# A change to a kernel

A Trainium2 kernel in raw Bass. Each change is traced through the code before it is run; then its result is given, and at the end why.

## The inputs

From the reference program:

~~~python
kernel_name = 'mk_xattn_ffn_d1_seqx_r2_7a18c0'
~~~

The reference program's inputs, by name, type and shape:

~~~text
x: float32 [16, 512, 512]
ctx_1024: float32 [16, 77, 512]
mask_Bx1xSxS2_ik0: int32 [16, 1, 512, 77]
L0_xattn_w_q: float32 [512, 512]
L0_xattn_b_q: float32 [512]
L0_xattn_w_k: float32 [512, 512]
L0_xattn_b_k: float32 [512]
L0_xattn_w_v: float32 [512, 512]
L0_xattn_b_v: float32 [512]
L0_xattn_w_out: float32 [512, 512]
L0_xattn_b_out: float32 [512]
L0_ffn_ln_gamma: float32 [512]
L0_ffn_ln_beta: float32 [512]
L0_ffn_fc1_q: int32 [512, 2048]
L0_ffn_fc1_scales: float32 [4, 2048]
L0_ffn_fc1_bias: float32 [2048]
L0_ffn_fc2_q: int32 [2048, 512]
L0_ffn_fc2_scales: float32 [16, 512]
L0_ffn_fc2_bias: float32 [512]
~~~

## The kernel

This version passes the check below. Parts that the changes do not touch are left out, as marked.

~~~python
from contextlib import ExitStack
import concourse.bass as bass
from concourse import mybir
F32 = mybir.dt.float32
F32R = mybir.dt.float32r
I32 = mybir.dt.int32
# ... lines 7 to 12 stand in the diff
BATCH, SEQ, DM = 16, 512, 512
KEYS = 77
HEADS, DK = 16, 32
FF = 2048
EPS = 1e-5
ZERO_POINT = 128.0
# ... lines 19 to 21 left out
KT = DM // P
HG = P // DK
GK = HG * KEYS
NF = FF // P
CUTS = (0, 103, 206, GK)
CTX = BATCH * KEYS
CHUNK_B = 4
CHUNK = CHUNK_B * KEYS
LAST = BATCH - 1
# ... lines 31 to 39 left out
def wait(eng, sem, value):
    if isinstance(value, int) and value <= 0:
        return
    eng.wait_ge(sem, value)
def by_parity(b, par):
    return b - par if par else b
def one(ap, b):
    return ap[b:b + 1] if isinstance(b, int) else ap[bass.ds(b, 1)]
def keys_and_values(nc, outer, ctxT, wT, b_k, b_v, k_dram, v_dram, w_q, w_o, k_diag, v_diag):
    ROWS = [(r, min(P, CTX - r)) for r in range(0, CTX, P)]
    NR = len(ROWS)
    NC = BATCH // CHUNK_B
    with ExitStack() as ctx:
        def sb(name, shape, dt=F32):
            return ctx.enter_context(nc.sbuf_tensor(name, shape, dt))
        def sem(name):
            return ctx.enter_context(nc.semaphore(name))
# ... lines 57 to 66 left out
        bank = [ctx.enter_context(nc.psum_tensor(f"kv_bank{i}", [P, 512], F32)) for i in range(4)]
        split_to = [w_k, w_v, w_q, w_o]
        factor = [1.0, 1.0, SCALE, 1.0]
        w_in = [sem(f"w_in{i}") for i in range(4)]
        c_in = [sem(f"ctx_in{i}") for i in range(NC)]
        bias_in = sem("kv_bias_in")
        w_hi, w_lo = sem("kv_w_hi"), sem("kv_w_lo")
        c_hi, c_lo = sem("ctx_hi"), sem("ctx_lo")
        full = sem("kv_full")
        k_hi, k_lo = sem("k_hi"), sem("k_lo")
        v_sum, v_hi, v_lo = sem("v_sum"), sem("v_hi"), sem("v_lo")
        k_kept = [sem(f"k_kept{i}") for i in range(2)]
        v_kept = [sem(f"v_kept{i}") for i in range(2)]
        block = ctx.enter_context(nc.Block())
        NK = NC * KT
        @block.sync
        def _(sp):
# ... lines 84 to 95 left out
            for c in range(2, NC):
                sp.wait_ge(c_lo, c - 1)
# ... lines 98 to 101 left out
            for n in range(NK):
                c, g = n // KT, n % KT
                sp.wait_ge(k_lo, n + 1)
                for part in (HI, LO):
                    sp.dma_start(
                        k_dram[c * CHUNK_B:(c + 1) * CHUNK_B, :, part, g, :].rearrange("b p k -> p b k").bitcast(F32),
                        k_out[n % 2][:, part, :].rearrange("p (b k) -> p b k", k=KEYS).bitcast(F32),
# ... lines 109 to 122 left out
        def _(act):
            def hi_w(i):
                act.wait_ge(w_in[i], 16)
                nc.scalar.activation(split_to[i][:, HI, :, :], raw[i % 2][:, :, :], ACT.Copy,
                                     scale=factor[i]).then_inc(w_hi, 1)
            def hi_ctx(c):
                act.wait_ge(c_in[c], 16)
                nc.scalar.activation(ctx_s[:, HI, :, c * CHUNK:(c + 1) * CHUNK], ctx_raw[c % 2][:, :, :],
                                     ACT.Copy).then_inc(c_hi, 1)
# ... lines 132 to 147 left out
            for r, (row, rows) in enumerate(ROWS):
# ... lines 149 to 151 left out
                nc.scalar.activation(v_out[r % 2][0:rows, HI, :], v32[r % 2][0:rows, :], ACT.Copy).then_inc(v_hi, 1)
        @block.vector
        def _(dve):
            def lo_w(i):
                dve.wait_ge(w_hi, i + 1)
                nc.vector.scalar_tensor_tensor(
                    out=split_to[i][:, LO, :, :], in0=raw[i % 2][:, :, :], scalar=factor[i],
                    in1=split_to[i][:, HI, :, :].bitcast(F32), op0=ALU.mult, op1=ALU.subtract).then_inc(w_lo, 1)
            def lo_ctx(c):
                dve.wait_ge(c_hi, c + 1)
                cols = slice(c * CHUNK, (c + 1) * CHUNK)
                nc.vector.tensor_tensor(ctx_s[:, LO, :, cols], ctx_raw[c % 2][:, :, :],
                                        ctx_s[:, HI, :, cols].bitcast(F32), ALU.subtract).then_inc(c_lo, 1)
# ... lines 165 to 170 left out
            for n in range(NK):
                g = n % KT
                dve.wait_ge(k_hi, n + 1)
                nc.vector.scalar_tensor_tensor(
                    out=k_out[n % 2][:, LO, :], in0=bank[n % 4][:, 0:CHUNK], scalar=bk[:, g:g + 1],
                    in1=k_out[n % 2][:, HI, :].bitcast(F32), op0=ALU.add, op1=ALU.subtract).then_inc(k_lo, 1)
                if n in (4, 8):
                    lo_w(1 + n // 4)
            def lo_v(r):
                rows = ROWS[r][1]
                dve.wait_ge(v_hi, r + 1)
                nc.vector.tensor_tensor(v_out[r % 2][0:rows, LO, :], v32[r % 2][0:rows, :],
                                        v_out[r % 2][0:rows, HI, :].bitcast(F32), ALU.subtract).then_inc(v_lo, 1)
            for r, (row, rows) in enumerate(ROWS):
                dve.wait_ge(full, NK + r + 1)
                wait(dve, v_lo, r - 1)
                nc.vector.tensor_tensor(v32[r % 2][0:rows, :], bank[(NK + r) % 4][0:rows, :], bv[0:rows, :],
                                        ALU.add).then_inc(v_sum, 1)
# ... lines 189 to 192 left out
        def _(pe):
            for n in range(NK):
# ... lines 195 to 197 left out
                if g == 0:
                    pe.wait_ge(c_lo, c + 1)
                if n >= 4:
                    pe.wait_ge(k_lo, n - 3)
                for i, (s, m) in enumerate(PASSES):
                    for k in range(KT):
                        mm = nc.tensor.matmul(bank[n % 4][:, 0:CHUNK], w_k[:, s, k, g * P:(g + 1) * P],
                                              ctx_s[:, m, k, c * CHUNK:(c + 1) * CHUNK],
                                              start=(i == 0 and k == 0), stop=(i == 2 and k == KT - 1))
                mm.then_inc(full, 1)
            pe.wait_ge(w_lo, 2)
            for r, (row, rows) in enumerate(ROWS):
# ... lines 210 to 213 left out
                for i, (s, m) in enumerate(PASSES):
                    for k in range(KT):
                        mm = nc.tensor.matmul(bank[(NK + r) % 4][0:rows, :], ctx_s[:, s, k, row:row + rows],
                                              w_v[:, m, k, :],
                                              start=(i == 0 and k == 0), stop=(i == 2 and k == KT - 1))
                mm.then_inc(full, 1)
# ... lines 220 to 241 left out
def attention(nc, x, mask, b_q, b_o, ident_dram, k_dram, v_dram, x2_dram, w_q, w_o, k_diag, v_diag):
    with ExitStack() as ctx:
        def sb(name, shape, dt=F32):
            return ctx.enter_context(nc.sbuf_tensor(name, shape, dt))
        def sem(name):
            return ctx.enter_context(nc.semaphore(name))
# ... lines 248 to 271 left out
        score = ctx.enter_context(nc.psum_tensor("score", [P, TT, 512], F32))
        work = [ctx.enter_context(nc.psum_tensor(f"work{i}", [P, 512], F32)) for i in range(2)]
        tbank = [ctx.enter_context(nc.psum_tensor(f"tbank{i}", [P, 512], F32)) for i in range(2)]
        const_in = sem("const_in")
        x_in = sem("x_in")
        mask_in, k_in, v_in = ([sem(f"{n}{i}") for i in range(2)] for n in ("mask_in", "k_in", "v_in"))
        res_in = [sem(f"res_in{t}") for t in range(TT)]
        x2_out = [sem(f"x2_out{t}") for t in range(TT)]
        half_set, ln_own, var_done, rstd_done, ln_done, xn_done = (
            sem(n) for n in ("half_set", "ln_own", "var_done", "rstd_done", "ln_done", "xn_done"))
        bias_done, res_ready = sem("bias_done"), sem("res_ready")
        work_full, work_free = sem("work_full"), sem("work_free")
        t_full, t_hi, t_lo = sem("t_full"), sem("t_hi"), sem("t_lo")
        x_hi, q_hi, a_hi = sem("x_hi"), sem("q_hi"), sem("a_hi")
        score_full, masked, peaked, bq_done = (sem(n) for n in ("score_full", "masked", "peaked", "bq_done"))
        exp_done, totalled, inverted, normed = (sem(n) for n in ("exp_done", "totalled", "inverted", "normed"))
        block = ctx.enter_context(nc.Block())
        def run(eng, start, body, end):
            start()
            body(0, 0)
            body(1, 1)
            with eng.Fori(1, BATCH // 2 - 1) as pair:
                body(pair * 2, 0)
                body(pair * 2 + 1, 1)
            body(BATCH - 2, 0)
            body(LAST, 1)
            end()
        def exists(b):
            return not isinstance(b, int) or 0 <= b < BATCH
        @block.sync
        def _(sp):
# ... lines 303 to 342 left out
            def start():
                load_x(0)
                sp.dma_start(ident[:, :], ident_dram).then_inc(const_in, 16)
                sp.dma_start(bq_in[:, :], b_q).then_inc(const_in, 16)
                sp.dma_start(bo[:, :], b_o.partition_broadcast(P)).then_inc(const_in, 16)
                load_mask(0, 0)
                load_k(0, 0)
                load_x(1)
                load_k(1, 1)
                load_mask(1, 1)
                load_v(0, 0)
            def body(b, par):
                load_res(b - 1, 0)
                load_x(b + 2)
                load_res(b - 1, 1)
                load_res(b - 1, 2)
                load_k(b + 2, par)
                store_x2(b - 2, 3)
                load_v(b + 1, 1 - par)
                load_res(b - 1, 3)
                load_mask(b + 2, par)
                for t in range(3):
                    store_x2(b - 1, t)
            def end():
                store_x2(LAST - 1, 3)
                for t in range(TT):
                    load_res(LAST, t)
                for t in range(TT):
                    store_x2(LAST, t)
                for t in range(TT):
                    sp.wait_ge(x2_out[t], 16 * BATCH)
            run(sp, start, body, end)
        @block.gpsimd
        def _(pool):
# ... lines 377 to 393 left out
            def start():
                nc.gpsimd.memset(minus_half[:, :], -0.5).then_inc(half_set, 1)
                pool.wait_ge(half_set, 1)
                finish_ln(0)
                finish_ln(1)
                norm(0, 0)
                pool.wait_ge(const_in, 48)
            def body(b, par):
                norm(b, 1)
                add_bo(b - 1, 0)
                norm(b, 2)
                add_bo(b - 1, 1)
                norm(b, 3)
                finish_ln(b + 2)
                add_bo(b - 1, 2)
                norm(b + 1, 0)
                add_bo(b - 1, 3)
            def end():
                for t in range(TT):
                    add_bo(LAST, t)
            run(pool, start, body, end)
        @block.scalar
        def _(act):
# ... lines 417 to 422 left out
            def x_his(b, k):
                if exists(b):
# ... lines 425 to 427 left out
                    nc.scalar.activation(xT[:, HI, k, :], tbank[bank_of(f"A{k}", b)][:, :],
                                         ACT.Copy).then_inc(x_hi, 1)
# ... lines 430 to 435 left out
            def t_his(b, g, t):
# ... lines 437 to 443 left out
                nc.scalar.activation(pT[0:n, g % 2, HI, t, :], tbank[bank_of(f"T{g}{t}", b)][0:n, :],
                                     ACT.Copy).then_inc(t_hi, 1)
            def exps(b, g, t):
                if exists(b):
                    if t == 0:
                        act.wait_ge(peaked, b * KT + (g + 1))
# ... lines 450 to 455 left out
            def a_his(b, par, g):
                if exists(b):
# ... lines 458 to 460 left out
                    nc.scalar.activation(aT[:, par, HI, g, :], work[bank_of(f"V{g}", b)][:, :],
                                         ACT.Copy).then_inc(a_hi, 1)
            def start():
                make_xn(0, range(TT))
                for k in range(KT):
                    x_his(0, k)
                act.wait_ge(bq_done, 1)
                for g in range(KT):
                    q_his(0, g)
                make_xn(1, range(TT))
                for t in range(TT):
                    exps(0, 0, t)
                for k in range(KT):
                    x_his(1, k)
                for t in range(TT):
                    exps(0, 1, t)
            def body(b, par):
                for g in range(KT):
                    eb, eg = (b, g + 2) if g < 2 else (b + 1, g - 2)
                    t_his(b, g, 0)
                    t_his(b, g, 1)
                    exps(eb, eg, 0)
                    exps(eb, eg, 1)
                    t_his(b, g, 2)
                    exps(eb, eg, 2)
                    q_his(b + 1, g)
                    if g == 2:
                        make_xn(b + 2, (0, 1))
                    exps(eb, eg, 3)
                    if g == 2:
                        make_xn(b + 2, (2, 3))
                    if g == 3:
                        for k in range(KT):
                            x_his(b + 2, k)
                    if g == 0:
                        a_his(b - 1, 1 - par, 3)
                    else:
                        a_his(b, par, g - 1)
            def end():
                a_his(LAST, 1, 3)
            run(act, start, body, end)
        @block.vector
        def _(dve):
# ... lines 504 to 510 left out
            def layernorm(b):
                if exists(b):
# ... lines 513 to 517 left out
                    nc.vector.tensor_scalar(var_eps[:, :], mv[:, :, 1], EPS, None, ALU.add).then_inc(var_done, 1)
# ... lines 519 to 524 left out
            def x_los(b, k):
                if exists(b):
                    dve.wait_ge(x_hi, b * KT + (k + 1))
                    nc.vector.tensor_tensor(xT[:, LO, k, :], tbank[bank_of(f"A{k}", b)][:, :],
                                            xT[:, HI, k, :].bitcast(F32), ALU.subtract).then_inc(t_lo, 1)
            def q_los(b, g):
                if exists(b):
                    dve.wait_ge(q_hi, b * KT + (g + 1))
                    nc.vector.scalar_tensor_tensor(
                        out=qT[:, g % 2, LO, :], in0=work[bank_of(f"Q{g}", b)][:, :], scalar=bq[:, g:g + 1],
                        in1=qT[:, g % 2, HI, :].bitcast(F32), op0=ALU.add, op1=ALU.subtract).then_inc(work_free, 1)
            def t_los(b, g, t):
                n = CUTS[t + 1] - CUTS[t]
                dve.wait_ge(t_hi, (b * KT + g) * 3 + (t + 1))
                nc.vector.tensor_tensor(pT[0:n, g % 2, LO, t, :], tbank[bank_of(f"T{g}{t}", b)][0:n, :],
                                        pT[0:n, g % 2, HI, t, :].bitcast(F32), ALU.subtract).then_inc(t_lo, 1)
            def a_los(b, par, g):
                if exists(b):
                    dve.wait_ge(a_hi, b * KT + (g + 1))
                    nc.vector.tensor_tensor(aT[:, par, LO, g, :], work[bank_of(f"V{g}", b)][:, :],
                                            aT[:, par, HI, g, :].bitcast(F32), ALU.subtract).then_inc(work_free, 1)
            def mask_scores(b, par, g):
                if exists(b):
# ... lines 548 to 552 left out
                    nc.vector.tensor_tensor(
# ... lines 554 to 556 left out
                        ALU.add).then_inc(masked, 1)
            def by_head(g):
                return prob[:, g, :, :].rearrange("p t (h k) -> p (t h) k", k=KEYS)
            def peaks(b, g):
                if exists(b):
                    dve.wait_ge(masked, b * KT + (g + 1))
                    nc.vector.tensor_reduce(neg_peak[:, g, :], by_head(g), AX.X, ALU.max,
                                            negate=True).then_inc(peaked, 1)
            def totals(b, g):
                if exists(b):
                    dve.wait_ge(exp_done, b * KT + (g + 1))
                    nc.vector.tensor_reduce(total[:, g, :], by_head(g), AX.X, ALU.add).then_inc(totalled, 1)
                    dve.wait_ge(totalled, b * KT + (g + 1))
                    nc.vector.reciprocal(inv[:, g, :], total[:, g, :]).then_inc(inverted, 1)
            def project(b, t):
                if exists(b):
                    dve.wait_ge(work_full, ordinal(f"O{t}", b) + 1)
                    dve.wait_ge(res_ready, b * TT + (t + 1))
                    nc.vector.tensor_tensor(res[:, t, :], work[bank_of(f"O{t}", b)][:, :], res[:, t, :],
                                            ALU.add).then_inc(work_free, 1)
            def start():
                nc.vector.memset(carrier[:, 0:1], 0.0)
                token_stats(0, range(TT))
                layernorm(0)
                dve.wait_ge(const_in, 48)
                nc.vector.tensor_scalar(bq[:, :], bq_in[:, :], SCALE, None, ALU.mult).then_inc(bq_done, 1)
                make_bias(0, 0)
                for k in range(KT):
                    x_los(0, k)
                dve.wait_ge(bq_done, 1)
                q_los(0, 0)
                q_los(0, 1)
                mask_scores(0, 0, 0)
                q_los(0, 2)
                peaks(0, 0)
                mask_scores(0, 0, 1)
                q_los(0, 3)
                token_stats(1, range(TT))
                layernorm(1)
                peaks(0, 1)
                mask_scores(0, 0, 2)
                peaks(0, 2)
                for k in range(KT):
                    x_los(1, k)
                totals(0, 0)
                totals(0, 1)
            def body(b, par):
                for g in range(KT):
                    t_los(b, g, 0)
                    t_los(b, g, 1)
                    if g == 0:
                        mask_scores(b, par, 3)
                    else:
                        mask_scores(b + 1, 1 - par, g - 1)
                    t_los(b, g, 2)
                    if g == 0:
                        peaks(b, 3)
                    else:
                        peaks(b + 1, g - 1)
                    q_los(b + 1, g)
                    if g == 3:
                        x_los(b + 2, 0)
                        x_los(b + 2, 1)
                    if g == 0:
                        project(b - 2, 3)
                        make_bias(b + 1, 1 - par)
                        token_stats(b + 2, (0, 1))
                        totals(b, 2)
                        a_los(b - 1, 1 - par, 3)
                    else:
                        project(b - 1, g - 1)
                        if g == 1:
                            token_stats(b + 2, (2, 3))
                            totals(b, 3)
                            layernorm(b + 2)
                        else:
                            totals(b + 1, g - 2)
                        if g == 3:
                            x_los(b + 2, 2)
                            x_los(b + 2, 3)
                        a_los(b, par, g - 1)
            def end():
                project(LAST - 1, 3)
                a_los(LAST, 1, 3)
                for t in range(TT):
                    project(LAST, t)
            run(dve, start, body, end)
        @block.tensor
        def _(pe):
# ... lines 646 to 651 left out
            def transpose_x(b, k):
                if exists(b):
# ... lines 654 to 656 left out
                    for t in range(TT):
                        mm = nc.tensor.transpose(to[:, t * P:(t + 1) * P], x_sb[:, t, k * P:(k + 1) * P],
                                                 ident[:, :])
                    mm.then_inc(t_full, 1)
            def queries(b, g):
                if exists(b):
# ... lines 663 to 665 left out
                    for i, (s, m) in enumerate(PASSES):
                        for k in range(KT):
                            mm = nc.tensor.matmul(to[:, :], w_q[:, s, k, g * P:(g + 1) * P], xT[:, m, k, :],
                                                  start=(i == 0 and k == 0), stop=(i == 2 and k == KT - 1))
                    mm.then_inc(work_full, 1)
            def scores(b, par, g):
                if exists(b):
# ... lines 673 to 676 left out
                    for t in range(TT):
                        for i, (s, m) in enumerate(PASSES):
                            mm = nc.tensor.matmul(score[:, t, 0:GK], qT[:, g % 2, s, t * P:(t + 1) * P],
                                                  k_diag[:, par, m * KT + g, :], start=(i == 0), stop=(i == 2))
                    mm.then_inc(score_full, 1)
            def transpose_p(b, g, t):
# ... lines 683 to 685 left out
                for tt in range(TT):
                    mm = nc.tensor.transpose(to[0:CUTS[t + 1] - CUTS[t], tt * P:(tt + 1) * P],
                                             prob[:, g, tt, CUTS[t]:CUTS[t + 1]], ident[:, :])
                mm.then_inc(t_full, 1)
            def weigh_values(b, par, g):
                if exists(b):
# ... lines 692 to 695 left out
                    for t in range(3):
                        n = CUTS[t + 1] - CUTS[t]
                        for i, (s, m) in enumerate(PASSES):
                            mm = nc.tensor.matmul(to[:, :], v_diag[0:n, par, t, s * KT + g, :],
                                                  pT[0:n, g % 2, m, t, :],
                                                  start=(t == 0 and i == 0), stop=(t == 2 and i == 2))
                    mm.then_inc(work_full, 1)
            def project(b, par, t):
                if exists(b):
# ... lines 705 to 707 left out
                    for i, (s, m) in enumerate(PASSES):
                        for g in range(KT):
                            mm = nc.tensor.matmul(to[:, :], aT[:, par, s, g, t * P:(t + 1) * P], w_o[:, m, g, :],
                                                  start=(i == 0 and g == 0), stop=(i == 2 and g == KT - 1))
                    mm.then_inc(work_full, 1)
            def start():
                pe.wait_ge(const_in, 48)
                for k in range(KT):
                    transpose_x(0, k)
                queries(0, 0)
                queries(0, 1)
                scores(0, 0, 0)
                queries(0, 2)
                scores(0, 0, 1)
                queries(0, 3)
                scores(0, 0, 2)
                for k in range(KT):
                    transpose_x(1, k)
            def body(b, par):
                for g in range(KT):
                    transpose_p(b, g, 0)
                    transpose_p(b, g, 1)
                    if g == 0:
                        scores(b, par, 3)
                    else:
                        scores(b + 1, 1 - par, g - 1)
                    transpose_p(b, g, 2)
                    queries(b + 1, g)
                    if g == 0:
                        project(b - 2, par, 3)
                        weigh_values(b - 1, 1 - par, 3)
                    else:
                        if g == 3:
                            transpose_x(b + 2, 0)
                            transpose_x(b + 2, 1)
                        project(b - 1, 1 - par, g - 1)
                        if g == 3:
                            transpose_x(b + 2, 2)
                            transpose_x(b + 2, 3)
                        weigh_values(b, par, g - 1)
            def end():
                project(LAST - 1, 0, 3)
                weigh_values(LAST, 1, 3)
                for t in range(TT):
                    project(LAST, 1, t)
            run(pe, start, body, end)
def feed_forward(nc, x2_dram, out, ident_dram, gamma, beta, q1, s1, b1, q2, s2, b2):
    with ExitStack() as ctx:
        def sb(name, shape, dt=F32):
            return ctx.enter_context(nc.sbuf_tensor(name, shape, dt))
        def sem(name):
# ... lines 759 to 770 stand in the diff
        b1_col = sb("b1_col", [P, NF])
        b2_half = sb("b2_half", [P, DM])
        x2 = sb("x2", [P, 2, TT, DM])
        h = sb("h", [P, TT, DM])
        h_f = sb("h_f", [P, 2, SEQ])
        stats, mv = sb("stats3", [P, TT, 6]), sb("mv3", [P, TT, 2])
# ... lines 777 to 779 left out
        h_scale, h_shift = rstds[:, 1, :], sb("h_shift", [P, TT])
        u_scale, u_shift = sb("u_scale", [P, TT]), sb("u_shift", [P, TT])
        y = sb("y", [P, 2, SEQ])
        th = sb("th", [P, 2, SEQ])
        a = sb("a", [P, 2, 2, SEQ], F32R)
        acc = ctx.enter_context(nc.psum_tensor("acc", [P, TT, 512], F32))
# ... lines 786 to 792 stand in the diff
            sem(n) for n in ("half_set3", "ln_own3", "var_done3", "rstd_done3", "ln_done3"))
        h_done, r_done, res_done = sem("h_done"), sem("r_done"), sem("res_done")
        h_full, h_scaled, h_hi, h_lo = sem("h_full"), sem("h_scaled"), sem("h_hi"), sem("h_lo")
        g_full, y_begun, added, th_done, a_done, a_hi, a_lo = (
            sem(n) for n in ("g_full", "y_begun", "added", "th_done", "a_done", "a_hi3", "a_lo3"))
        f2_done, acc_full, out_ready = sem("f2_done"), sem("acc_full"), sem("out_ready")
        block = ctx.enter_context(nc.Block())
        AHEAD = 2
# ... lines 801 to 803 left out
        NEXT_H = {10: 0, 11: 1, 12: 2, 13: 3}
        NEXT_RES = {12: (0, 1), 13: (2, 3)}
        H_EARLY = (0, 1)
        def run(eng, start, body, end):
            start()
            body(0, 0)
            body(1, 1)
            with eng.Fori(1, BATCH // 2 - 1) as pair:
                body(pair * 2, 0)
                body(pair * 2 + 1, 1)
            body(BATCH - 2, 0)
            body(LAST, 1)
            end()
        def exists(b):
            return not isinstance(b, int) or 0 <= b < BATCH
        def first(b):
            return isinstance(b, int) and b == 0
        def back(b, f, steps):
            return (b, f - steps) if f >= steps else (b - 1, f - steps + NF)
        @block.sync
        def _(sp):
# ... lines 825 to 836 left out
            def load_w(f):
                if f >= LOADS:
                    sp.wait_ge(w2_lo, f - LOADS + 1)
                cols = slice(f * P, (f + 1) * P)
                sp.dma_start(w1_codes[:, :, cols], q1.rearrange("(k p) n -> p k n", p=P)[:, :, cols]
                             ).then_inc(w_in[f % LOADS], 16)
                sp.dma_start(w2_codes[:, LO, f, :], q2[cols, :]).then_inc(w_in[f % LOADS], 16)
                sp.dma_start(w2_f[:, HI, f, :], s2[f, :].partition_broadcast(P)).then_inc(w_in[f % LOADS], 16)
            def start():
                load_x2(0, 0)
                load_w(0)
                for to, of in ((ident, ident_dram), (gam, gamma), (bet, beta), (b1_col, b1)):
                    sp.dma_start(to[:, :], of).then_inc(const_in, 16)
                sp.dma_start(s1_col[:, :, :], s1).then_inc(const_in, 16)
                load_w(1)
                sp.dma_start(b2_half[:, :], b2.partition_broadcast(P)).then_inc(const_in, 16)
                load_w(2)
                load_x2(1, 1)
                for f in range(3, NF):
                    load_w(f)
            def body(b, par):
                if not first(b):
                    store(b - 1, 1 - par)
                    load_x2(b + 1, 1 - par)
            def end():
                store(LAST, 1)
                for i in range(2):
                    sp.wait_ge(out_kept[i], 8 * TT * BATCH)
            run(sp, start, body, end)
        @block.gpsimd
        def _(pool):
            def residual(b, par):
                if exists(b):
                    for t in range(TT):
                        pool.wait_ge(r_done, b * TT + (t + 1))
                        nc.gpsimd.tensor_tensor(x2[:, par, t, :], x2[:, par, t, :], b2_half[:, :],
                                                ALU.add).then_inc(res_done, 1)
            def finish_ln(b):
                if exists(b):
# ... lines 876 to 878 left out
                                            ALU.pow).then_inc(rstd_done, 1)
                    pool.wait_ge(rstd_done, b + 1)
                    nc.gpsimd.tensor_tensor(h_shift[:, :], neg_mean[:, :], h_scale, ALU.mult).then_inc(ln_done, 1)
                    nc.gpsimd.tensor_tensor(u_shift[:, :], neg_mean[:, :], rstds[:, 0, :], ALU.mult).then_inc(ln_done, 1)
                    nc.gpsimd.tensor_scalar(u_scale[:, :], rstds[:, 0, :], 1.0, None, ALU.add).then_inc(ln_done, 1)
# ... lines 884 to 895 stand in the diff
                        pool.wait_ge(h_hi, b * KT + (k + 1))
                        nc.gpsimd.tensor_tensor(hT[par][:, LO, k, :], h_f[:, k % 2, :],
                                                hT[par][:, HI, k, :].bitcast(F32), ALU.subtract).then_inc(h_lo, 1)
            def start():
                nc.gpsimd.memset(minus_half[:, :, :], -0.5).then_inc(half_set, 1)
# ... lines 901 to 918 stand in the diff
                residual(b + 1, 1 - par)
            run(pool, start, body, lambda: None)
        @block.scalar
        def _(act):
            def make_h(b, par, tiles):
                if exists(b):
                    if tiles[0] == 0:
                        act.wait_ge(ln_done, b * 3 + 3)
                        if exists(b - 1):
                            act.wait_ge(h_full, b * KT)
                    for t in tiles:
                        nc.scalar.activation(h[:, t, :], x2[:, par, t, :], ACT.Identity,
                                             scale=rstds[:, 1, t:t + 1], bias=h_shift[:, t:t + 1]).then_inc(h_done, 1)
            def make_r(b, par, tiles):
                if exists(b):
                    for t in tiles:
# ... lines 935 to 937 left out
            def h_his(b, par, k):
                if exists(b):
                    act.wait_ge(h_full, b * KT + (k + 1))
                    wait(act, h_lo, b * KT + (k - 1))
                    nc.scalar.activation(h_f[:, k % 2, :], g_bank[k][:, :], ACT.Identity,
                                         scale=gam[:, k:k + 1], bias=bet[:, k:k + 1]).then_inc(h_scaled, 1)
                    act.wait_ge(h_scaled, b * KT + (k + 1))
                    if k == 0 and exists(b - 2):
# ... lines 946 to 951 stand in the diff
            def begin(b, f):
                n = b * NF + f
                act.wait_ge(g_full, n * KT + 1)
                wait(act, a_lo, n - 1)
                nc.scalar.activation(y[:, f % 2, :], g_bank[0][:, :], ACT.Identity, scale=s1_col[:, 0, f:f + 1],
                                     bias=b1_col[:, f:f + 1]).then_inc(y_begun, 1)
            def tanh(b, f):
                if exists(b):
                    act.wait_ge(added, (b * NF + (f + 1)) * ADDS)
                    nc.scalar.activation(th[:, f % 2, :], y[:, f % 2, :], ACT.Tanh, scale=0.5).then_inc(th_done, 1)
            def a_his(b, f):
                if exists(b):
                    n = b * NF + f
                    act.wait_ge(a_done, n + 1)
                    wait(act, f2_done, n - 1)
                    nc.scalar.activation(a[:, f % 2, HI, :], y[:, f % 2, :], ACT.Copy).then_inc(a_hi, 1)
            def start():
                act.wait_ge(const_in, 96)
                make_h(0, 0, range(TT))
                split_w(0)
                for k in range(KT):
                    h_his(0, 0, k)
                split_w(1)
                make_r(0, 0, range(TT))
            def body(b, par):
                for f in range(NF):
                    if f - 1 in NEXT_H and NEXT_H[f - 1] not in H_EARLY:
                        h_his(b + 1, 1 - par, NEXT_H[f - 1])
                    begin(b, f)
                    tanh(*back(b, f, 1))
                    a_his(*back(b, f, 1))
                    if f in NEXT_H and NEXT_H[f] in H_EARLY:
                        h_his(b + 1, 1 - par, NEXT_H[f])
                    if first(b) and f + AHEAD < NF:
                        split_w(f + AHEAD)
                    if f in NEXT_ROWS:
                        make_h(b + 1, 1 - par, NEXT_ROWS[f])
                    if f in NEXT_RES:
                        make_r(b + 1, 1 - par, NEXT_RES[f])
            def end():
                tanh(LAST, NF - 1)
                a_his(LAST, NF - 1)
            run(act, start, body, end)
        @block.vector
        def _(dve):
            def token_stats(b, par, tiles):
                if exists(b):
                    if tiles[0] == 0:
                        dve.wait_ge(x2_in[par], by_parity(b, par) * 8 + 16)
                        wait(dve, ln_done, b * 3)
                    for t in tiles:
                        nc.vector.bn_stats(stats[:, t, :], x2[:, par, t, :]).then_inc(own, 1)
            def layernorms(b):
                if exists(b):
# ... lines 1006 to 1011 left out
                    nc.vector.tensor_scalar(var_eps[:, 0, :], var, EPS, None, ALU.add).then_inc(var_done, 1)
                    nc.vector.tensor_scalar(var_eps[:, 1, :], var, 1.0 + EPS, EPS * EPS,
                                            ALU.mult, ALU.add).then_inc(var_done, 1)
                    nc.vector.tensor_scalar(neg_mean[:, :], mean, -1.0, None, ALU.mult).then_inc(var_done, 1)
            def split_w(f):
                dve.wait_ge(w2_hi, f + 1)
# ... lines 1018 to 1023 stand in the diff
                if k == 1:
                    dve.wait_ge(y_begun, n + 1)
                else:
                    dve.wait_ge(added, n * ADDS + (k - 1))
                nc.vector.scalar_tensor_tensor(out=y[:, f % 2, :], in0=g_bank[k][:, :], scalar=s1_col[:, k, f:f + 1],
                                               in1=y[:, f % 2, :], op0=ALU.mult, op1=ALU.add).then_inc(added, 1)
            def activate(b, f):
                if exists(b):
                    dve.wait_ge(th_done, b * NF + (f + 1))
                    nc.vector.scalar_tensor_tensor(out=y[:, f % 2, :], in0=th[:, f % 2, :], scalar=1.0,
                                                   in1=y[:, f % 2, :], op0=ALU.add, op1=ALU.mult).then_inc(a_done, 1)
            def a_los(b, f):
                if exists(b):
                    dve.wait_ge(a_hi, b * NF + (f + 1))
                    nc.vector.tensor_tensor(a[:, f % 2, LO, :], y[:, f % 2, :], a[:, f % 2, HI, :].bitcast(F32),
                                            ALU.subtract).then_inc(a_lo, 1)
            def outputs(b, par, tiles):
                if exists(b):
                    for t in tiles:
                        if t < TT - 1:
                            dve.wait_ge(acc_full, b * (TT - 1) + (t + 1))
                        else:
                            dve.wait_ge(f2_done, b * NF + NF)
                        dve.wait_ge(res_done, b * TT + (t + 1))
                        nc.vector.tensor_tensor(x2[:, par, t, :], acc[:, t, :], x2[:, par, t, :],
                                                ALU.add).then_inc(out_ready, 1)
            def start():
                nc.vector.memset(carrier[:, 0:1], 0.0)
                dve.wait_ge(const_in, 96)
# ... lines 1053 to 1060 stand in the diff
                        outputs(b - 1, 1 - par, (2,))
                    add_group(b, f, 1)
                    if f == 2:
                        outputs(b - 1, 1 - par, (3,))
                    activate(*back(b, f, 1))
                    add_group(b, f, 2)
                    if f == 1:
                        outputs(b - 1, 1 - par, (0,))
                    a_los(*back(b, f, 1))
                    if f == 1:
# ... lines 1071 to 1077 stand in the diff
                        layernorms(b + 1)
            def end():
                activate(LAST, NF - 1)
                a_los(LAST, NF - 1)
                outputs(LAST, 1, range(TT))
            run(dve, start, body, end)
        @block.tensor
        def _(pe):
            def transpose_h(b, k):
                if exists(b):
                    if k == 0:
                        pe.wait_ge(h_done, b * TT + TT)
                    for t in range(TT):
                        mm = nc.tensor.transpose(g_bank[k][:, t * P:(t + 1) * P], h[:, t, k * P:(k + 1) * P],
                                                 ident[:, :])
                    mm.then_inc(h_full, 1)
            def group_used(b, f, k):
                if k == 0:
# ... lines 1096 to 1114 stand in the diff
                n = b * NF + f
                pe.wait_ge(a_lo, n + 1)
                if first(b):
                    pe.wait_ge(w2_lo, f + 1)
                for t in range(TT):
                    if f == 0 and exists(b - 1):
                        pe.wait_ge(out_ready, b * TT + (t - 3))
                    for i, (s, m) in enumerate(PASSES):
                        mm = nc.tensor.matmul(acc[:, t, :], a[:, f % 2, s, t * P:(t + 1) * P], w2[:, m, f, :],
                                              start=(f == 0 and i == 0), stop=(f == NF - 1 and i == 2))
                    if f == NF - 1 and t < TT - 1:
                        mm.then_inc(acc_full, 1)
                mm.then_inc(f2_done, 1)
            def next_h(b, f):
                if exists(b + 1):
                    group_used(b, f, NEXT_H[f])
                    transpose_h(b + 1, NEXT_H[f])
            def start():
# ... lines 1133 to 1150 stand in the diff
    v_dram = nc.dram_tensor("v_kept_dram", (CTX, 2 * DM), F32R, kind="Internal").ap()
    x2_dram = nc.dram_tensor("x2_kept_dram", (BATCH, SEQ, DM), F32, kind="Internal").ap()
    with ExitStack() as ctx:
        w_q = ctx.enter_context(nc.sbuf_tensor("w_q", [P, 2, KT, DM], F32R))
        w_o = ctx.enter_context(nc.sbuf_tensor("w_o", [P, 2, KT, DM], F32R))
        k_diag = ctx.enter_context(nc.sbuf_tensor("k_diag", [P, 2, 2 * KT, GK], F32R))
        v_diag = ctx.enter_context(nc.sbuf_tensor("v_diag", [P, 2, 3, 2 * KT, P], F32R))
# ... lines 1158 to 1160 left out
def kernel(x, ctx_1024, mask_Bx1xSxS2_ik0, L0_xattn_w_q, L0_xattn_b_q, L0_xattn_w_k, L0_xattn_b_k, L0_xattn_w_v,
# ... lines 1162 to 1168 left out
    arrays = {
        "x": x,
        "ctxT": np.asarray(ctx_1024).reshape(CTX, DM).T,
        "mask": np.asarray(mask_Bx1xSxS2_ik0).reshape(BATCH, SEQ, KEYS),
# ... lines 1173 to 1184 left out
        "fc1_scales": np.asarray(L0_ffn_fc1_scales).reshape(KT, NF, P).transpose(2, 0, 1),
# ... lines 1186 to 1196 left out
    out = nc.dram_tensor("out_x", (BATCH, SEQ, DM), F32, kind="ExternalOutput").ap()
    xattn_ffn(nc, *args, out)
    return run_bass_kernel_spmd(nc, [given], core_ids=[0]).results[0]["out_x"]
~~~

## The check

Each version is built for the chip and then run in the instruction-level simulator with its race detector on. The run must end, and the outputs must be finite and agree with the reference within bounds. A version can fail by a data race, a semaphore race, a deadlock, NaN or inf, wrong values, a read of memory that it has not written, or a refusal by the build. The simulator fills memory that was never written with NaN and refuses most reads of bytes that still belong to an earlier tile.

## Change 1, to the kernel above

~~~diff
--- before.py
+++ after.py
@@ -7,6 +7,7 @@
 ALU = mybir.AluOpType
 ACT = mybir.ActivationFunctionType
 AX = mybir.AxisListType
+RMAX = bass.bass_isa.ReduceOp.max
 P = 128
 HI, LO = 0, 1
 PASSES = ((HI, HI), (HI, LO), (LO, HI))
@@ -759,12 +760,17 @@
             return ctx.enter_context(nc.semaphore(name))
         ident = sb("ident3", [P, P])
         w1_at = nc.sbuf_base
-        w1 = sb("w1", [P, KT, FF], F32R)
+        w1_lo = sb("w1_lo", [P, KT, FF], F32R)
         w1_codes = nc.alloc_sbuf_tensor_at("w1_codes", [P, KT, FF], I32, offset=w1_at)
+        w1_f = nc.alloc_sbuf_tensor_at("w1_f", [P, KT, FF], F32, offset=w1_at)
         w2_at = nc.sbuf_base
         w2 = sb("w2", [P, 2, NF, DM], F32R)
         w2_codes = nc.alloc_sbuf_tensor_at("w2_codes", [P, 2, NF, DM], I32, offset=w2_at)
         w2_f = nc.alloc_sbuf_tensor_at("w2_f", [P, 2, NF, DM], F32, offset=w2_at)
+        w1_hi = sb("w1_hi", [P, KT, FF], F32R)
+        lo_peak = sb("lo_peak", [P, NF * KT])
+        row_peak, any_peak = sb("row_peak", [P, 1]), sb("any_peak", [P, 1])
+        lo_used = sb("lo_used", [P, 1], I32)
         hT = [sb(f"hT{i}", [P, 2, KT, SEQ], F32R) for i in range(2)]
         gam, bet = sb("gamma_col", [P, KT]), sb("beta_col", [P, KT])
         s1_col = sb("s1_col", [P, KT, NF])
@@ -786,7 +792,10 @@
         g_bank = [ctx.enter_context(nc.psum_tensor(f"g_bank{k}", [P, 512], F32)) for k in range(KT)]
         const_in, b2_done = sem("const_in3"), sem("b2_done")
         w_in = [sem(f"w_in3_{i}") for i in range(LOADS)]
-        w1_done, q_f, w_f, w2_hi, w2_lo = (sem(n) for n in ("w1_done", "q_f", "w_f", "w2_hi", "w2_lo"))
+        c_f, q_f, w_f, w2_hi, w2_lo = (sem(n) for n in ("c_f", "q_f", "w_f", "w2_hi", "w2_lo"))
+        c_hi, c_lo, peaked, all_peaked, lo_known = (
+            sem(n) for n in ("c_hi", "c_lo", "lo_peaked", "lo_all_peaked", "lo_known"))
+        any_peaked = sem("lo_any_peaked")
         x2_in = [sem(f"x2_in{i}") for i in range(2)]
         out_kept = [sem(f"out_kept{i}") for i in range(2)]
         half_set, own, var_done, rstd_done, ln_done = (
@@ -884,12 +893,17 @@
             def dequantise(f):
                 cols = slice(f * P, (f + 1) * P)
                 pool.wait_ge(w_in[f % LOADS], 48 * (f // LOADS + 1))
-                nc.gpsimd.tensor_scalar(w1[:, :, cols], w1_codes[:, :, cols], -ZERO_POINT, None,
-                                        ALU.add).then_inc(w1_done, 1)
+                nc.gpsimd.tensor_scalar(w1_f[:, :, cols], w1_codes[:, :, cols], -ZERO_POINT, None,
+                                        ALU.add).then_inc(c_f, 1)
                 w = w2_f[:, LO, f, :]
                 nc.gpsimd.tensor_scalar(w, w2_codes[:, LO, f, :], -ZERO_POINT, None, ALU.add).then_inc(q_f, 1)
                 pool.wait_ge(q_f, f + 1)
                 nc.gpsimd.tensor_tensor(w, w, w2_f[:, HI, f, :], ALU.mult).then_inc(w_f, 1)
+            def code_lo(f):
+                cols = slice(f * P, (f + 1) * P)
+                pool.wait_ge(c_hi, f + 1)
+                nc.gpsimd.tensor_tensor(w1_lo[:, :, cols], w1_f[:, :, cols], w1_hi[:, :, cols].bitcast(F32),
+                                        ALU.subtract).then_inc(c_lo, 1)
             def h_los(b, par):
                 if exists(b):
                     for k in range(KT):
@@ -901,18 +915,22 @@
                 pool.wait_ge(half_set, 1)
                 finish_ln(0)
                 dequantise(0)
+                code_lo(0)
                 h_los(0, 0)
                 dequantise(1)
+                code_lo(1)
                 pool.wait_ge(b2_done, 1)
             def body(b, par):
                 if first(b):
-                    for f in range(AHEAD, 2 * AHEAD):
+                    for f in range(AHEAD, NF):
                         dequantise(f)
-                    residual(0, 0)
-                    for f in range(2 * AHEAD, NF):
-                        dequantise(f)
+                        code_lo(f)
+                        if f == 2 * AHEAD:
+                            residual(0, 0)
                         if f == AHEAD + min(NEXT_ROWS):
                             finish_ln(1)
+                    pool.wait_ge(all_peaked, 1)
+                    nc.gpsimd.partition_all_reduce(any_peak[:, :], row_peak[:, :], P, RMAX).then_inc(any_peaked, 1)
                 else:
                     finish_ln(b + 1)
                 h_los(b + 1, 1 - par)
@@ -946,6 +964,9 @@
                         act.wait_ge(g_full, (b - 1) * (NF * KT))
                     nc.scalar.activation(hT[par][:, HI, k, :], h_f[:, k % 2, :], ACT.Copy).then_inc(h_hi, 1)
             def split_w(f):
+                act.wait_ge(c_f, f + 1)
+                cols = slice(f * P, (f + 1) * P)
+                nc.scalar.activation(w1_hi[:, :, cols], w1_f[:, :, cols], ACT.Copy).then_inc(c_hi, 1)
                 act.wait_ge(w_f, f + 1)
                 nc.scalar.activation(w2[:, HI, f, :], w2_f[:, LO, f, :], ACT.Copy,
                                      scale=0.25).then_inc(w2_hi, 1)
@@ -1018,6 +1039,17 @@
                 nc.vector.scalar_tensor_tensor(out=w2[:, LO, f, :], in0=w2_f[:, LO, f, :], scalar=0.25,
                                                in1=w2[:, HI, f, :].bitcast(F32),
                                                op0=ALU.mult, op1=ALU.subtract).then_inc(w2_lo, 1)
+            def peak_of_lo(f):
+                dve.wait_ge(c_lo, f + 1)
+                nc.vector.tensor_reduce(lo_peak[:, f * KT:(f + 1) * KT],
+                                        w1_lo[:, :, f * P:(f + 1) * P].bitcast(F32), AX.X, ALU.max,
+                                        apply_absolute_value=True).then_inc(peaked, 1)
+            def gather_peaks():
+                dve.wait_ge(peaked, NF)
+                nc.vector.tensor_reduce(row_peak[:, :], lo_peak[:, :], AX.X, ALU.max).then_inc(all_peaked, 1)
+            def know_lo():
+                dve.wait_ge(any_peaked, 1)
+                nc.vector.tensor_scalar(lo_used[:, :], any_peak[:, :], 0.0, None, ALU.not_equal).then_inc(lo_known, 1)
             def add_group(b, f, k):
                 n = b * NF + f
                 dve.wait_ge(g_full, n * KT + (k + 1))
@@ -1053,8 +1085,9 @@
                 token_stats(0, 0, range(TT))
                 layernorms(0)
                 nc.vector.tensor_scalar(b2_half[:, :], b2_half[:, :], 0.5, None, ALU.mult).then_inc(b2_done, 1)
-                split_w(0)
-                split_w(1)
+                for f in range(AHEAD):
+                    split_w(f)
+                    peak_of_lo(f)
             def body(b, par):
                 for f in range(NF):
                     if f == 2:
@@ -1071,7 +1104,12 @@
                         outputs(b - 1, 1 - par, (1,))
                     if first(b) and f + AHEAD < NF:
                         split_w(f + AHEAD)
+                        peak_of_lo(f + AHEAD)
                     add_group(b, f, 3)
+                    if first(b) and f == NF - AHEAD:
+                        gather_peaks()
+                    if first(b) and f == NF - 1:
+                        know_lo()
                     if f in NEXT_STATS:
                         token_stats(b + 1, 1 - par, (NEXT_STATS[f],))
                     if f == max(NEXT_STATS):
@@ -1096,19 +1134,22 @@
                     wait(pe, y_begun, b * NF + (f + 1))
                 else:
                     wait(pe, added, (b * NF + f) * ADDS + k)
-            def fc1(b, par, f):
+            def fc1(b, par, f, lo):
                 if f == 0:
                     pe.wait_ge(h_lo, b * KT + KT)
                 if first(b):
-                    pe.wait_ge(w1_done, f + 1)
+                    pe.wait_ge(c_lo, f + 1)
+                cols = slice(f * P, (f + 1) * P)
                 for k in range(KT):
                     group_used(*back(b, f, 1), k)
                     if f and NEXT_H.get(f - 1) == k and exists(b + 1):
                         pe.wait_ge(h_scaled, (b + 1) * KT + (k + 1))
-                    for part in (HI, LO):
-                        mm = nc.tensor.matmul(g_bank[k][:, :], w1[:, k, f * P:(f + 1) * P], hT[par][:, part, k, :],
-                                              start=(part == HI), stop=(part == LO))
-                    mm.then_inc(g_full, 1)
+                    nc.tensor.matmul(g_bank[k][:, :], w1_hi[:, k, cols], hT[par][:, HI, k, :], start=True, stop=False)
+                    if lo:
+                        nc.tensor.matmul(g_bank[k][:, :], w1_lo[:, k, cols], hT[par][:, HI, k, :],
+                                         start=False, stop=False)
+                    nc.tensor.matmul(g_bank[k][:, :], w1_hi[:, k, cols], hT[par][:, LO, k, :],
+                                     start=False, stop=True).then_inc(g_full, 1)
             def fc2(b, f):
                 if not exists(b):
                     return
@@ -1133,18 +1174,31 @@
                 pe.wait_ge(const_in, 96)
                 for k in range(KT):
                     transpose_h(0, k)
-            def body(b, par):
+            def body(b, par, lo):
                 for f in range(NF):
-                    fc1(b, par, f)
+                    fc1(b, par, f, lo)
                     if f in NEXT_H and NEXT_H[f] in H_EARLY:
                         next_h(b, f)
                     fc2(*back(b, f, 2))
                     if f in NEXT_H and NEXT_H[f] not in H_EARLY:
                         next_h(b, f)
-            def end():
+            def others(lo):
+                body(1, 1, lo)
+                with pe.Fori(1, BATCH // 2 - 1) as pair:
+                    body(pair * 2, 0, lo)
+                    body(pair * 2 + 1, 1, lo)
+                body(BATCH - 2, 0, lo)
+                body(LAST, 1, lo)
                 fc2(LAST, NF - 2)
                 fc2(LAST, NF - 1)
-            run(pe, start, body, end)
+            start()
+            body(0, 0, True)
+            pe.wait_ge(lo_known, 1)
+            used = pe.value_load(lo_used[0:1, 0:1], min_val=0, max_val=1)
+            with pe.If(used != 0):
+                others(True)
+            with pe.Else():
+                others(False)
 def xattn_ffn(nc, x, ctxT, mask, wqT, b_q, wkT, b_k, wvT, b_v, woT, b_o, ident, gamma, beta, q1, s1, b1, q2, s2, b2,
               out):
     k_dram = nc.dram_tensor("k_kept_dram", (BATCH, P, 2, KT, KEYS), F32R, kind="Internal").ap()
~~~

### Trace

1. The hunks, in order.
 - `RMAX` names a reduce operator.
 - Allocation: `w1` becomes `w1_lo`, `w1_f` is a third view at `w1_at`, and `w1_hi` [P,4,2048], `lo_peak`, `row_peak`, `any_peak` and `lo_used` are new.
 - Semaphores: `w1_done` goes; `c_f`, `c_hi`, `c_lo`, `peaked`, `all_peaked`, `any_peaked` and `lo_known` arrive.
 - GpSimd: `dequantise` writes `w1_f`; `code_lo` is new; `start` and `body` are reordered, with a wait and a `partition_all_reduce` before `h_los`.
 - ScalarE: `split_w` first writes `w1_hi`.
 - VectorE: `peak_of_lo`, `gather_peaks` and `know_lo` are new, with calls in `start` and `body`.
 - TensorE: `fc1` takes `lo`, waits on `c_lo` and issues two or three matmuls per k; after batch 0 a branch on `lo_used` selects `others(True)` or `others(False)`.

2. Space. The new `w1_hi` takes 4*2048*4 = 32768 bytes per partition. Printed tensors: ident 512, w1_lo 32768, w2 65536, w1_hi 32768, lo_peak 256, the three [P,1] tensors 12, hT 32768, gam and bet 32, s1_col 256, b1_col 64, b2_half 2048, x2 16384, h 8192, h_f 4096, stats and mv 128, h_shift, u_scale and u_shift 48, y 4096, th 4096, a 8192. The sum is 212252. The Trainium skill's SBUF page gives about 208 KiB usable, about 212,800, so about 550 bytes remain. Lines 777 to 779 (`rstds`, `var_eps`, `neg_mean`, `minus_half` and probably `carrier`) are left out. At [P,2,TT] or less each takes up to 32 bytes, and rounding small tensors to 32 bytes costs roughly 170 more. It fits if the omitted ones are that small and if the attention weights are released, which is also not printed. No refusal is shown.

3. The aliased bytes. For columns f, the DMA writes `w1_codes`, and Pool waits `w_in` and writes `w1_f` in place elementwise (`c_f`). ScalarE waits `c_f >= f+1`, reads `w1_f` and writes `w1_hi` (`c_hi`). Pool waits `c_hi >= f+1` and writes `w1_lo` over `w1_f`. TensorE and VectorE wait `c_lo >= f+1`. Each step has a completion semaphore; the chain closes at `pool.wait_ge(c_hi, f + 1)`.

4. Start sections. Pool's `code_lo(0)` needs `c_hi` 1. ScalarE gives it in `split_w(0)`, which comes after `make_h(0, ...)`; that needs `ln_done` 3 from `finish_ln(0)`, earlier on Pool. `h_los(0, 0)` then raises `h_lo` to 4 as ScalarE runs `h_his(0, 0, k)`. For k=2 and 3 ScalarE waits `h_lo` 1 and 2, and Pool is already in `h_los`. `dequantise(1)` and `code_lo(1)` pair with `split_w(1)`. VectorE's `peak_of_lo(0)` and `peak_of_lo(1)` follow `c_lo` 1 and 2, and `b2_done` is raised before them. The start finishes.

5. First body trips. Pool runs f=2: `dequantise(2)` gives `c_f` 3, then `code_lo(2)` waits `c_hi` 3. ScalarE in trip f=0 runs `begin(0, 0)`, then `split_w(2)`, giving `c_hi` 3. TensorE's `fc1` for f=0 needs only `c_lo` 1. So Pool is now tied to ScalarE: `code_lo(f)` cannot pass until ScalarE reaches trip f-2. The old Pool loop ran ahead without any wait on ScalarE's splits.

6. Middle trips: does `finish_ln(1)` still come in time? Let m be min(NEXT_ROWS), whose value is left out. Pool calls it after `code_lo(2+m)`, which needs `c_hi` m+3. ScalarE gives that in trip m by `split_w(m + AHEAD)`, written before `make_h` in the same trip. So `make_h`'s wait on `ln_done` 6 is not blocked by that `c_hi` wait. `residual(0, 0)` at f=4 needs `r_done`, raised in ScalarE's `start`.

7. Late trips: does anything ScalarE waits for come only after Pool's loop? `h_lo` for batch 1 comes from `h_los(b + 1, 1 - par)`, the last part of Pool's body 0, after `code_lo(15)` and after `pool.wait_ge(all_peaked, 1)`. ScalarE's trips with `NEXT_H = {10: 0, 11: 1, 12: 2, 13: 3}`, `H_EARLY = (0, 1)`:
 - f=10: `h_his(1, 1, 0)` waits `h_lo >= 4 + (0-1) = 3`. The count is 4, so it passes. Then `split_w(12)`.
 - f=11: `h_his(1, 1, 1)` waits `h_lo >= 4`, which passes. Then `split_w(13)`.
 - f=12: no `h_his`. `split_w(14)` gives `c_hi` 15.
 - f=13: the trip opens with `h_his(1, 1, 2)`, because `f - 1` = 12 maps to 2, which is not in `H_EARLY`. It waits `wait(act, h_lo, b * KT + (k - 1))`, that is 4+1 = 5.

8. Who raises `h_lo` to 5? Only Pool, in `h_los(1, 1)` at k=0. Pool must first finish its loop up to f=15. There `code_lo(15)` waits `c_hi >= 16`, which comes from ScalarE's `split_w(15)`, called by `split_w(f + AHEAD)` at f=13, after the `h_his` at the top of that trip and after `begin(0, 13)`. ScalarE holds at `h_lo` 5 with `c_hi` at 15; Pool holds at `c_hi` 16 with `h_lo` at 4. Each waits on an increment that stands behind the other's wait in program order.

9. Could the wait be skipped? The helper drops a wait only for an integer value of 0 or less, and 5 is neither. The call is guarded by `exists(b + 1)` with b=0, and batch 1 exists. Batch 0 is emitted as `body(0, 0)` with plain integers, so `first(b)` holds and Pool's loop is present. The old text had no `c_hi` wait on Pool: `dequantise(15)` needed only `w_in` and its own `q_f`, so `h_los(1, 1)` could follow before ScalarE's trip 13. The cycle is therefore new.

10. A second cycle lies behind it. `all_peaked` needs VectorE's `gather_peaks()` at f=14, and that waits `peaked >= 16`. VectorE's trip 13 has `add_group(0, 13, 1)` waiting `y_begun >= 14`, from `begin(0, 13)`, which is itself behind ScalarE's wait on `h_lo` 5. So even with `code_lo(15)` passed, Pool would hold at `all_peaked` before `h_los`.

11. Remaining places. `partition_all_reduce` reads `row_peak` after `all_peaked`, `know_lo` waits `any_peaked`, and TensorE waits `lo_known` before `value_load`. The two-matmul form keeps `start=True` on the first and `stop=True` on the last, with `g_full` on the last, so one increment per k remains. Dropping the `w1_lo` pass when every peak is zero adds nothing but zeros. The new reduces read SBUF on VectorE and the subtraction runs on SBUF in GpSimd, so no PSUM rule is met.

12. Weighing. The ordering of `w1_f`, `w1_hi` and `w1_lo` closes, and the space is tight but appears to fit. The cycle of steps 7 and 8 holds on every schedule, since it rests on program order in two queues and fixed counts, and it is met in batch 0 before any output can complete. The forecast is a hang: ScalarE at `h_lo >= 5`, Pool at `c_hi >= 16`, with VectorE and TensorE stopping behind them. A build refusal over space or the new reduce call is the smaller alternative.

Verdict before the run: it deadlocks (chance of passing: 3 in 100).

### Result

The version deadlocked.

~~~text
DeadlockException: Deadlock detected!
simulate(): machine quiescent with 33 timeline(s) still parked — deadlock:
  core 0 I-5176: parked on SemWait { wait: SyncWait { sync_type: semaphore, id: 205, ant_name: Some("out_ready"), wait_mode: sem_ge_imm, wait_value: Some(1), wait_reg: None }, receive_overhead_ns: 0 }
  core 0 I-5457: parked on SemWait { wait: SyncWait { sync_type: semaphore, id: 174, ant_name: Some("c_hi"), wait_mode: sem_ge_imm, wait_value: Some(16), wait_reg: None }, receive_overhead_ns: 35 }
  core 0 I-5822: parked on SemWait { wait: SyncWait { sync_type: semaphore, id: 195, ant_name: Some("h_lo"), wait_mode: sem_ge_imm, wait_value: Some(5), wait_reg: None }, receive_overhead_ns: 8 }
[cut]
~~~

## Trying a fix

Steps 7 and 8 found it: the message, cut after three parked instructions, shows Pool's `c_hi` at 16 against ScalarE's `h_lo` at 5. Step 10's `all_peaked` cycle lies behind. Pool must run `h_los` for k=0 and 1 before `code_lo(15)`, which cures both.

~~~diff
--- before.py
+++ after.py
@@ -905,7 +905,7 @@
                 nc.gpsimd.tensor_tensor(w1_lo[:, :, cols], w1_f[:, :, cols], w1_hi[:, :, cols].bitcast(F32),
                                         ALU.subtract).then_inc(c_lo, 1)
-            def h_los(b, par):
-                if exists(b):
-                    for k in range(KT):
+            def h_los(b, par, ks=range(KT)):
+                if exists(b):
+                    for k in ks:
                         pool.wait_ge(h_hi, b * KT + (k + 1))
                         nc.gpsimd.tensor_tensor(hT[par][:, LO, k, :], h_f[:, k % 2, :],
@@ -930,9 +930,12 @@
                         if f == AHEAD + min(NEXT_ROWS):
                             finish_ln(1)
+                        if f == NF - AHEAD:
+                            h_los(b + 1, 1 - par, (0, 1))
                     pool.wait_ge(all_peaked, 1)
                     nc.gpsimd.partition_all_reduce(any_peak[:, :], row_peak[:, :], P, RMAX).then_inc(any_peaked, 1)
                 else:
                     finish_ln(b + 1)
-                h_los(b + 1, 1 - par)
+                    h_los(b + 1, 1 - par, (0, 1))
+                h_los(b + 1, 1 - par, (2, 3))
                 residual(b + 1, 1 - par)
             run(pool, start, body, lambda: None)
~~~

After `code_lo(14)`, Pool finds `h_hi` at 6 from ScalarE's trips 10 and 11 and raises `h_lo` to 6. Trips 13 and 14 then pass their waits for 5 and 6, so `split_w(15)` and later `gather_peaks()` run. Batches after the first keep their order, and no space is added. The remaining risk is what the hang hid: the all-reduce, `value_load` and TensorE's branch have not yet run. A pass is likelier than not. Chance of passing: 77 in 100.

The patched version passed the check.

The run confirms the new order for `h_lo`, in the simulator only. A run takes one arm of TensorE's branch, so the other stays untested. The fault is cured and the change kept. "Pool must run" is too strong: ScalarE's `split_w` ahead of `h_his` in its trip, with the all-reduce after `h_los`, would by the same counts also serve; that order was not run.

## Why change 1 failed

The rule comes from the code: each queue's program order plus the fixed semaphore counts. Before the change the same `h_his` wait was harmless, because Pool's loop never waited on ScalarE's `c_hi` and could reach `h_los`. A chip would hang as well: the Trainium skill's page on debugging hangs names unsatisfiable semaphore waits as a cause.

The trace in hindsight. The forecast was right; steps 7 and 8 decided it.

Step 5 is false twice. "needs only `c_lo` 1": `fc1` at f=0 also has `pe.wait_ge(h_lo, b * KT + KT)`, that is 4. "without any wait on ScalarE's splits": `w_in` of later loads follows `sp.wait_ge(w2_lo, f - LOADS + 1)`, hence `w2_hi` from `split_w`, for f from `LOADS` on (its value is left out); and `residual(0, 0)`, between the old text's two `for` loops, waits `r_done`, raised in ScalarE's `start` after `split_w(1)`. Step 9's conclusion still holds: for f=15 and any `LOADS` of at least 1 that asks at most `w2_lo` 15, from VectorE's `split_w(14)` in trip 12.

Step 7 calls `h_los` the last part of Pool's body 0; `residual(b + 1, 1 - par)` follows it, and nothing turns on that.

Step 2 rested on left-out tensors; the patched version keeps those allocations and was built, so the space doubt closes. Step 10's second cycle is real. The patched version keeps the `all_peaked` wait ahead of tiles 2 and 3 and is still free of the cycle, since the last batch 1 `h_his`, for k=3, asks for `h_lo` 6, which tiles 0 and 1 supply.

To carry over. When an engine's loop gains a wait on another engine's progress, list what that other engine waits for before the awaited increment, and check that whatever of it comes from the first engine, directly or through other engines, is issued before the new wait, not after it.
